# A change to a kernel

A Trainium2 kernel in raw Bass. Each change is traced through the code before it is run; then its result is given, and at the end why.

## The inputs

From the reference program:

~~~python
kernel_name = 'mk_gps_d1_gnn_r8_096f5d'
~~~

The reference program's inputs, by name, type and shape:

~~~text
x: float32 [1250, 512]
src: int32 [40000]
dst: int32 [40000]
L0_gnn_gate_W: float32 [512, 4]
L0_gnn_gate_b: float32 [4]
L0_gnn_Wl: float32 [4, 2, 512, 512]
L0_gnn_bl: float32 [4, 2, 512]
L0_gnn_Wr: float32 [4, 2, 512, 512]
L0_mix_ln1_g: float32 [2, 512]
L0_mix_ln1_b: float32 [2, 512]
L0_mix_ln2_g: float32 [2, 512]
L0_mix_ln2_b: float32 [2, 512]
L0_mix_Wq: float32 [2, 512, 512]
L0_mix_bq: float32 [2, 512]
L0_mix_Wk: float32 [2, 512, 512]
L0_mix_bk: float32 [2, 512]
L0_mix_Wv: float32 [2, 512, 512]
L0_mix_bv: float32 [2, 512]
L0_mix_Wo: float32 [2, 512, 512]
L0_mix_bo: float32 [2, 512]
L0_mix_proj: float32 [2, 256, 64]
L0_mix_W1: float32 [2, 512, 2048]
L0_mix_b1: float32 [2, 2048]
L0_mix_W2: float32 [2, 2048, 512]
L0_mix_b2: float32 [2, 512]
~~~

## The kernel

This version passes the check below. Parts that the changes do not touch are left out, as marked.

~~~python
from contextlib import ExitStack
import numpy as np
import concourse.bass as bass
from concourse import mybir
F32 = mybir.dt.float32
F32R = mybir.dt.float32r
F16 = mybir.dt.float16
BF16 = mybir.dt.bfloat16
I32 = mybir.dt.int32
ACT = mybir.ActivationFunctionType
ALU = mybir.AluOpType
X = mybir.AxisListType.X
MAX_REDUCE = bass.bass_isa.ReduceOp.max
N, D, E = 1250, 512, 40000
T = 10
P = N // T
K = D // 128
CHUNKS = ((0, 500), (500, 500), (1000, 250))
GROUPS3 = ((0, 4), (4, 8), (8, 10))
CE = 125
NC = E // CE
CQ, CR = 4, NC // 4
# ... lines 23 to 26 left out
GW = DG * T
# ... lines 28 to 32 left out
EXPERTS = 4
DEPTH, HEADS, DH, M = 2, 8, 64, 256
PAIRS = HEADS // 2
FF = 2048
FT = FF // 128
NORM = float(DH) ** -0.25
# ... lines 39 to 44 stand in the diff
class OnChip:
    pass
def tile(t):
    return slice(t * P, (t + 1) * P)
def emit_norm_stats(nc, vec, act_done, std_ready, seen, src, st, mv, rstd, std):
    for t in range(T):
        last = nc.vector.bn_stats(st[:, t, :], src[:, t, :])
    vec.drain()
    for t in range(T):
        last = nc.vector.bn_aggr(mv[:, t, :], st[:, t, :])
    last.then_inc(std_ready, 1)
    vec.wait_ge(act_done, seen)
    nc.vector.reciprocal(rstd[:], std[:])
    vec.drain()
def stage_normalise_and_index(nc, m, x, src, dst, xn_dram):
    with ExitStack() as ctx:
        def sb(name, shape, dt=F32):
            return ctx.enter_context(nc.sbuf_tensor(name, shape, dt))
        def sem(name):
            return ctx.enter_context(nc.semaphore(name))
        x_in = nc.alloc_sbuf_tensor_at("x_in", [P, T, D], F32, offset=m.at_parts)
        st = sb("st0", [P, T, 6])
        mv = sb("mv0", [P, T, 2])
        std = sb("std0", [P, T])
        rstd = sb("rstd0", [P, T])
        edge_i = sb("edge_i", [CR, 2, CQ, CE], I32)
        edge_f = sb("edge_f", [CR, 2, CQ, CE])
        src_tile = sb("src_tile", [CR, CQ, CE])
        src_row = sb("src_row", [CR, CQ, CE])
        key = sb("key", [CR, CQ, CE])
# ... lines 75 to 90 left out
        x_loaded = [sem("x_loaded0"), sem("x_loaded1")]
        edges_loaded = sem("edges_loaded")
        consts_made = sem("consts_made")
        ident_cleared = sem("ident_cleared")
        var_ready = sem("var_ready")
        std_made = sem("std_made")
        xn_ready = sem("xn_ready")
        xn_turned = sem("xn_turned")
        xnT_copied = sem("xnT_copied")
        keys_ready = sem("keys_ready")
        keys_turned = sem("keys_turned")
# ... lines 102 to 104 left out
        xv = x.rearrange("(t p) d -> p t d", p=P)
        H = T // 2
# ... lines 107 to 116 stand in the diff
            @block.gpsimd
            def _(pool):
                pool.memset(m.ident[:], 0.0).then_inc(ident_cleared, 1)
                pool.wait_ge(ident_cleared, 1)
                pool.affine_select(out=m.ident[:], in_=m.ident[:], compare_op=ALU.not_equal, fill=1.0,
# ... lines 122 to 124 left out
                pool.iota(step_i[:], pattern=[[0, CQ], [-B, CR // B]], base=-B, channel_multiplier=1).then_inc(consts_made, 1)
# ... lines 126 to 129 left out
                pool.partition_all_reduce(ends_all[:], ends[:], CR, MAX_REDUCE).then_inc(ends_global, 1)
            @block.scalar
            def _(act):
                act.wait_ge(consts_made, 7)
                act.wait_ge(var_ready, 1)
                nc.scalar.activation(std[:], mv[:, :, 1], ACT.Sqrt, bias=m.eps_col[0:P, :]).then_inc(std_made, 1)
                for t in range(T):
                    act.wait_ge(xn_turned, t + 1)
                    nc.scalar.activation(m.xnT[:, :, tile(t)],
                                         m.ps[:, t % 4, 0:D // 128 * P].rearrange("p (k n) -> p k n", k=K),
                                         ACT.Copy).then_inc(xnT_copied, 1)
# ... lines 141 to 152 stand in the diff
                nc.vector.tensor_scalar(src_tile[:], edge_f[:, 0], float(P), None, ALU.is_ge)
                for k in range(2, T):
                    vec.drain()
                    nc.vector.scalar_tensor_tensor(src_tile[:], edge_f[:, 0], float(k * P), src_tile[:], ALU.is_ge, ALU.add)
                vec.drain()
                nc.vector.scalar_tensor_tensor(src_row[:], src_tile[:], -float(P), edge_f[:, 0], ALU.mult, ALU.add)
                nc.vector.scalar_tensor_tensor(key[:], edge_f[:, 1], float(T), src_tile[:], ALU.mult, ALU.add)\
                    .then_inc(keys_ready, 1)
# ... lines 161 to 181 left out
                for n in range(2):
                    nc.vector.tensor_reduce(ends[:, n, :], cand[:, n].rearrange("p q g -> p g q"), X, ALU.max)\
                        .then_inc(ends_local, 1) if n else \
# ... lines 185 to 190 stand in the diff
                nc.vector.tensor_scalar(rng[:, 0], rng[:, 0], float(NB - 1), None, ALU.min)
                vec.drain()
                nc.vector.tensor_tensor(rng[:, 1], ends_all[0:1, 1], rng[:, 0], ALU.subtract)
# ... lines 194 to 210 left out
                vec.wait_ge(keys_turned, 1)
                nc.vector.tensor_copy(m.src_rowT[:], m.ps[0:CE, 4, 0:NC])
                nc.vector.tensor_copy(m.keyT[:], m.ps[0:CE, 5, 0:NC])
# ... lines 214 to 219 stand in the diff
                        pe.wait_ge(xnT_copied, t - 3)
                    for k in range(K):
# ... lines 222 to 232 stand in the diff
        def sb(name, shape, dt):
            return ctx.enter_context(nc.sbuf_tensor(name, shape, dt))
        def sem(name):
            return ctx.enter_context(nc.semaphore(name))
# ... lines 237 to 253 left out
        with nc.Block() as block:
# ... lines 255 to 283 left out
            def _(pe):
                pe.sem_inc(slots_free, SLOTS)
                pe.wait_ge(zeroed, 1)
                with pe.Fori(0, NG // BANKS) as turn:
                    for bank in range(BANKS):
                        g = turn * BANKS + bank
                        acc = m.ps[0:P, bank, 0:GW]
# ... lines 291 to 305 left out
            def _(act):
                act.sem_inc(banks_free, BANKS)
                with act.Fori(0, NC // R // 2) as pair:
                    for half in range(2):
# ... lines 310 to 313 left out
                        nc.scalar.activation(row_hot[:, bass.ds(r * R, R), :], off_squared[:, half], ACT.Relu,
                                             bias=m.ones[0:CE, 0:1], scale=-1.0).then_inc(rows_ready, 1)
                with act.Fori(0, NG // BANKS) as turn:
                    for bank in range(BANKS):
                        g = turn * BANKS + bank
                        act.wait_ge(group_counted, g + 1)
                        act.wait_ge(group_counted, 1)
# ... lines 321 to 327 stand in the diff
        def sem(name):
            return ctx.enter_context(nc.semaphore(name))
        gw = sb("gw", [128, K, EXPERTS])
        gb = sb("gb", [P, EXPERTS])
        lg = sb("lg", [P, T, EXPERTS])
        top = sb("top", [P, T])
        total = sb("total", [P, T])
        gates = sb("gates", [P, EXPERTS, T])
        rank = sb("rank", [P, EXPERTS, T])
# ... lines 337 to 347 stand in the diff
        gate_exp = sem("gate_exp")
# ... lines 349 to 352 left out
        mean_high = sem("mean_high")
# ... lines 354 to 381 stand in the diff
                                last = nc.tensor.matmul(m.ps[0:P, 3, t:t + 1], deg_part[:, tile(t)], m.ones[0:P, 0:1],
                                                        start=True, stop=True)
                            last.then_inc(deg_summed, 1)
                        if n >= RING:
                            pe.wait_ge(mean_ready, n - RING + 1)
# ... lines 387 to 392 left out
            def _(act):
# ... lines 394 to 397 left out
                for n, (f, (c0, cn)) in enumerate(SUMS):
                    act.wait_ge(mean_ready, n + 1)
                    nc.scalar.activation(m.parts[:, MEAN, 0, f, c0:c0 + cn], mean[:, n % 2, 0:cn], ACT.Copy).then_inc(mean_high, 1)
            @block.gpsimd
            def _(pool):
# ... lines 403 to 405 left out
                for n, (f, (c0, cn)) in enumerate(SUMS):
                    pool.wait_ge(mean_high, n + 1)
                    pool.tensor_tensor(m.parts[:, MEAN, 1, f, c0:c0 + cn], mean[:, n % 2, 0:cn],
                                       m.parts[:, MEAN, 0, f, c0:c0 + cn].bitcast(F32), ALU.subtract).then_inc(mean_low, 1)
            @block.vector
            def _(vec):
                nc.vector.tensor_reduce(deg_part[:], m.adjT[:, :, 0:N].rearrange("p s d -> p d s"), X, ALU.add)\
# ... lines 413 to 419 stand in the diff
                vec.drain()
                nc.vector.tensor_tensor(lg[:], lg[:], top[:].unsqueeze(2).to_broadcast([P, T, EXPERTS]), ALU.subtract)\
# ... lines 422 to 435 stand in the diff
                for i, (d0, dn) in enumerate(CHUNKS):
                    nc.vector.tensor_reduce(top_chunk[:, i:i + 1], m.ps[0:1, i, 0:dn], X, ALU.max)
# ... lines 438 to 441 left out
                for n, (f, (c0, cn)) in enumerate(SUMS):
# ... lines 443 to 445 left out
                    nc.vector.tensor_tensor(mean[:, n % 2, 0:cn], m.ps[:, 4 + n % RING, 0:cn], inv_row[:, c0:c0 + cn],
                                            ALU.mult).then_inc(mean_ready, 1)
# ... lines 448 to 455 left out
                for e in range(EXPERTS):
# ... lines 457 to 464 left out
                    nc.vector.scalar_tensor_tensor(m.gate[:, e, :], rank[:, e, :], 1.5, gates[:, e, :], ALU.is_lt, ALU.mult)
def emit_split_product(nc, out, lhs, rhs, first, last):
    lhs_high, lhs_low = lhs
    rhs_high, rhs_low = rhs
# ... lines 469 to 477 stand in the diff
    ORDER = (("first", 0), ("first", 1), ("second", 0), ("first", 2), ("second", 1), ("second", 2))
    with ExitStack() as ctx:
        def sb(name, shape, dt=F32):
            return ctx.enter_context(nc.sbuf_tensor(name, shape, dt))
        def sem(name):
            return ctx.enter_context(nc.semaphore(name))
# ... lines 484 to 486 left out
        bl1 = sb("bl1", [128, EXPERTS * K])
        bl2 = sb("bl2", [P, D])
        BLOCK_BYTES, G_BYTES = K * D * 4, T * D * 4
        at_h = -(-nc.sbuf_base // 64) * 64
# ... lines 491 to 503 stand in the diff
        g_in = place("g_in", [P, G_RING, D], F32, at_acc + G_BYTES)
        assert at_acc + G_BYTES + G_RING * D * 4 <= m.at_parts + 4 * K * N * 4
# ... lines 506 to 520 stand in the diff
            sem("g_high"), sem("g_low"), sem("out_summed"), sem("out_read"), sem("out_added"), sem("gnn_stored"))
        TILES = [range(*c) for c in GROUPS3]
        with nc.Block() as block:
            @block.sync
            def _(sp):
                def load_block(n):
                    W, layer = (Wl, Wr)[n % 2], n // 2 % 2
                    if n >= LAND:
                        sp.wait_ge(w_split, n - LAND + 1)
                    sp.dma_start(landing[:, n % LAND], W[n // 4, layer].rearrange("(k p) n -> p k n", p=128)).then_inc(landed[n % LAND], 16)
                def store(e, c):
                    for t in TILES[c]:
                        sp.wait_ge(g_staged, e * T + t + 1 + 2)
                        sp.dma_start(g_dram[e, t], staged[:, t % 2, 0]).then_inc(g_stored[t % 2], 16)
                        sp.wait_ge(u_staged, e * T + t + 1 + 2)
                        sp.dma_start(u_dram[e, t], staged[:, t % 2, 1]).then_inc(u_stored[t % 2], 16)
                def load_g(e, t):
                    n = e * T + t
                    if n >= G_RING:
                        sp.wait_ge(g_low, n - G_RING + 1)
                    sp.dma_start(g_in[:, n % G_RING], g_dram[e, t]).then_inc(g_loaded[n % G_RING], 16)
                def load_u(e, t):
                    n = e * T + t
# ... lines 544 to 551 stand in the diff
                load_block(3)
                for e in range(EXPERTS):
                    if e:
                        sp.wait_ge(bl2_used, e)
                    sp.dma_start(bl2[:], bl[e, 1].partition_broadcast(P)).then_inc(bl2_loaded, 16)
# ... lines 557 to 560 left out
                    if e == LAST:
                        sp.wait_ge(h_summed, EXPERTS * HN)
                        sp.dma_start(adj[:].bitcast(F32), adj_dram).then_inc(adj_loaded, 16)
                        for n in range(2):
# ... lines 565 to 571 stand in the diff
                    store(e, 2)
# ... lines 573 to 581 stand in the diff
                            load_g(e + 1, t)
                sp.wait_ge(out_added, EXPERTS * T)
                sp.dma_start(gnn_dram.rearrange("(t p) d -> p t d", p=P), acc[:]).then_inc(gnn_stored, 16)
# ... lines 585 to 646 left out
            def _(act):
                def weight_high(block_n, e):
                    n = block_n % 2
                    act.wait_ge(landed[n], e * 32 + 16 * (block_n // 2 + 1))
                    dst = (w1, w2)[block_n // 2 % 2]
                    nc.scalar.activation(dst[:, n, 0], landing[:, n], ACT.Copy).then_inc(w_high, 1)
                def hidden(e, c):
                    c0, cn = CHUNKS[c]
                    for f in range(K):
                        n = c * K + f
                        act.wait_ge(h_summed, e * HN + (n + 1))
# ... lines 658 to 661 left out
                def stage_g(e, c):
                    for t in TILES[c]:
# ... lines 664 to 669 stand in the diff
                    for layer, c in ORDER:
                        if layer == "first":
# ... lines 672 to 677 stand in the diff
                    act.wait_ge(u_summed, e * T + T)
# ... lines 679 to 682 left out
                weight_high(1, 0)
# ... lines 684 to 696 stand in the diff
                    n = block_n % 2
                    pool.wait_ge(w_high, e * 4 + (block_n + 1))
                    dst = (w1, w2)[block_n // 2 % 2]
                    pool.tensor_tensor(dst[:, n, 1], landing[:, n], dst[:, n, 0].bitcast(F32), ALU.subtract).then_inc(w_split, 1)
                def expert(e, last):
                    weight_low(2, e)
                    weight_low(3, e)
                    for c, (c0, cn) in enumerate(CHUNKS):
                        for f in range(K):
                            n = c * K + f
                            pool.wait_ge(h_high, e * HN + (n + 1))
                            pool.tensor_tensor(hT[:, c % 2, 1, f, 0:cn], tmp[:, n % 2, 0:cn], hT[:, c % 2, 0, f, 0:cn].bitcast(F32),
                                               ALU.subtract).then_inc(h_low, 1)
# ... lines 710 to 725 left out
            def _(vec):
# ... lines 727 to 731 left out
                with vec.Fori(0, EXPERTS) as e:
                    for layer, c in ORDER:
# ... lines 734 to 739 left out
                        else:
                            if c == 0:
                                vec.wait_ge(bl2_loaded, e * 16 + 16)
                            for t in TILES[c]:
                                vec.wait_ge(u_summed, e * T + (t + 1))
                                vec.wait_ge(u_stored[t % 2], e * (16 * T // 2) + 16 * (t // 2 + 1))
                                nc.vector.tensor_tensor(staged[:, t % 2, 1], m.ps[0:P, 4 + t % 2 * 2 + 1, :], bl2[:], ALU.add)\
# ... lines 747 to 754 stand in the diff
                        vec.wait_ge(out_summed, n + 1)
                        vec.wait_ge(u_loaded[n % U_RING], 16 * (n // U_RING + 1))
                        nc.vector.scalar_tensor_tensor(o[:, t % 2, :], m.ps[0:P, t % 2, :], m.inv_col[:, t:t + 1], u_in[:, n % U_RING],
                                                       ALU.mult, ALU.add).then_inc(out_read, 1)
                        vec.drain()
# ... lines 760 to 766 stand in the diff
    W1 = [4 + 2 * b for b in range(QUARTERS)]
    W2 = [5 + 2 * b for b in range(QUARTERS)]
    SLOT = [0, 1, 0, 1] + [0, 1, 2, 3] * (QUARTERS // 2)
    VW = DH + 1
    OUT_TILES = 512 // (2 * VW)
    CW = 6 * K + FT
    xm = m.xm
    with ExitStack() as ctx:
        def sb(name, shape, dt=F32):
            return ctx.enter_context(nc.sbuf_tensor(name, shape, dt))
        def sem(name):
            return ctx.enter_context(nc.semaphore(name))
# ... lines 779 to 792 left out
        st = sb("st1", [P, T, 6])
        mv = sb("mv1", [P, T, 2])
        std = sb("std1", [P, T])
        rstd = sb("rstd1", [P, T])
# ... lines 797 to 804 left out
        eps_feature = sb("eps_feature", [128, 1])
# ... lines 806 to 818 stand in the diff
        kp = place("kp", [P, 2, T, D], F32, at_kp)
        landing = place("landing", [128, K, D], F32, at_kp + 2 * SLOT_BYTES)
        v = place("v", [P, T, HEADS, VW], F32, at_v)
        o = place("o", [P, T, D], F32, at_o)
        z = o
# ... lines 824 to 830 stand in the diff
        var_ready, std_made, z_ready, y_turned = sem("var_ready1"), sem("std_made1"), sem("z_ready"), sem("y_turned")
# ... lines 832 to 841 left out
        wo_summed, wo_added, h_summed, ff_summed, ff_added = (
# ... lines 843 to 847 left out
        HQ = K * len(CHUNKS)
# ... lines 849 to 856 left out
        assert sorted(t for tiles in FEATURES_AT for t in tiles) == list(range(T)) and len(FEATURES_AT) == T + 2
        OUT_GROUPS = [(t, min(t + OUT_TILES, T)) for t in range(0, T, OUT_TILES)]
        NOG = PAIRS * len(OUT_GROUPS)
# ... lines 860 to 866 stand in the diff
                for i in range(DEPTH):
                    blocks = [w[a][i] for a in ("Wq", "Wk", "Wv", "Wo")]
                    for b in range(QUARTERS):
                        blocks += [w["W1"][i, :, b * D:(b + 1) * D], w["W2"][i, b * D:(b + 1) * D, :]]
                    for n, a in enumerate(blocks):
# ... lines 872 to 875 left out
                        sp.dma_start(landing[:], a.rearrange("(k p) n -> p k n", p=128)).then_inc(w_landed, 16)
                        if n == WQ:
# ... lines 878 to 880 left out
                            for c in range(2):
                                sp.dma_start(proj[:, :, c, :], pv).then_inc(proj_loaded, 16)
                            if i:
# ... lines 884 to 889 stand in the diff
                    return slots[SLOT[n]]
                def turn_rows(i, half):
                    for n, (k, (t0, t1)) in enumerate(TURNS):
# ... lines 893 to 1139 left out
            def _(vec):
# ... lines 1141 to 1145 left out
                    last = nc.vector.memset(halves[h * DH:(h + 1) * DH, h:h + 1], 0.5)
                last.then_inc(halves_ready, 1)
# ... lines 1148 to 1154 stand in the diff
                        nc.vector.bn_stats(st[:, t, :], xm[:, t, :])
                    vec.drain()
                    for t in range(t0, t1):
                        last = nc.vector.bn_aggr(mv[:, t, :], st[:, t, :])
                    last.then_inc(var_ready, 1)
                    vec.wait_ge(std_made, i * 6 + (half * 3 + g + 1))
                    nc.vector.reciprocal(rstd[:, t0:t1], std[:, t0:t1])
                    vec.drain()
                    for t in range(t0, t1):
                        nc.vector.tensor_scalar(z[:, t, :], xm[:, t, :], mv[:, t, 0:1], rstd[:, t:t + 1],
                                                ALU.subtract, ALU.mult).then_inc(z_ready, 1)
# ... lines 1166 to 1168 left out
                with vec.Fori(0, DEPTH) as i:
# ... lines 1170 to 1194 left out
                    for b in ATTENTION:
                        jk, jf = keys_of(b), features_of(b)
                        for s in range(T + 2):
# ... lines 1198 to 1216 left out
                            if b >= 0 and 0 <= t < T and (t % OUT_TILES == OUT_TILES - 1 or t == T - 1):
# ... lines 1218 to 1220 left out
                                ov = m.ps[0:P, 4 + group % 2, 0:n * 2 * VW].rearrange("p (t h c) -> p t h c", h=2, c=VW)
# ... lines 1222 to 1246 left out
                    for b in range(QUARTERS):
# ... lines 1248 to 1250 left out
                        for t in range(T):
                            vec.wait_ge(ff_summed, i * FT_ALL + (b * T + t + 1))
                            nc.vector.tensor_tensor(xm[:, t, :], xm[:, t, :], m.ps[0:P, t % 2, :], ALU.add).then_inc(ff_added, 1)
                        vec.drain()
            @block.gpsimd
            def _(pool):
                def weight_low(i, n):
                    pool.wait_ge(w_high, i * BLOCKS + n + 1)
                    pool.tensor_tensor(slots[SLOT[n]][:, 1], landing[:], slots[SLOT[n]][:, 0].bitcast(F32), ALU.subtract).then_inc(w_split, 1)
# ... lines 1260 to 1266 stand in the diff
                        split_low(i, n, yT[:, 1, k, t0 * P:t1 * P], yT[:, 0, k, t0 * P:t1 * P], (t1 - t0) * P)
                    weight_low(i, WK)
                    pool.wait_ge(rows_loaded, i * 48 + 48)
                    for t in range(T):
                        pool.tensor_tensor(xm[:, t, :], xm[:, t, :], rows[:, 1, :], ALU.add).then_inc(bo_added, 1)
# ... lines 1272 to 1286 left out
                    for t in range(T):
                        pool.tensor_tensor(xm[:, t, :], xm[:, t, :], rows[:, 2, :], ALU.add).then_inc(b2_added, 1)
                    for b in range(QUARTERS):
                        for c, (c0, cn) in enumerate(CHUNKS):
                            for f in range(K):
                                split_low(i, 2 * G + b * HQ + c * K + f, hT[:, 1, f, c0:c0 + cn], hT[:, 0, f, c0:c0 + cn], cn)
                            if c == 0:
# ... lines 1294 to 1309 stand in the diff
        rstd = sb("rstd2", [P, T])
        count_i = sb("count_i", [P, 2, DIGITS], I32)
        down = sb("down", [P, DIGITS])
        up = sb("up", [P, DIGITS])
# ... lines 1314 to 1324 left out
        result_i = sb("result_i", [P, T], I32)
        nibble_i = sb("nibble_i", [P, 2, T], I32)
# ... lines 1327 to 1351 stand in the diff
                nc.scalar.activation(std[:], mv[:, :, 1], ACT.Sqrt, bias=m.eps_col[0:P, :]).then_inc(std_made, 1)
            @block.vector
            def _(vec):
                v = nc.vector
# ... lines 1356 to 1372 stand in the diff
                for n, c in enumerate((MARK, SHL, SHR)):
                    v.tensor_scalar(flag[:, n, :], ln[:, :, c], 0.5, None, ALU.is_gt)
# ... lines 1375 to 1417 left out
                for a in range(2):
                    v.tensor_tensor(hot[:, :, a, :], hot[:, :, a, :], amp[:].unsqueeze(2).to_broadcast([P, T, DIGITS]), ALU.mult)
                vec.drain()
# ... lines 1421 to 1428 stand in the diff
    g_dram = nc.dram_tensor("g_dram", [EXPERTS, T, P, D], F32, kind="Internal").ap()
    u_dram = nc.dram_tensor("u_dram", [EXPERTS, T, P, D], F32, kind="Internal").ap()
    gnn_dram = nc.dram_tensor("gnn_dram", [N, D], F32, kind="Internal").ap()
    with ExitStack() as ctx:
        ctx.enter_context(nc.allow_non_contiguous_dma(reason="bias vectors, one feature per partition"))
        def sb(name, shape, dt=F32):
            return ctx.enter_context(nc.sbuf_tensor(name, shape, dt))
        m = OnChip()
        m.ps = ctx.enter_context(nc.psum_tensor("ps", [128, 8, 512], F32))
        m.ident = sb("ident", [128, 128])
        m.ones = sb("ones", [128, 128])
        m.eps_col = sb("eps_col", [128, 1])
# ... lines 1441 to 1446 stand in the diff
            m.at_parts = -(-nc.sbuf_base // 32) * 32
            m.parts = gsb("parts", [128, 2, 2, K, N], F32R)
            with ExitStack() as counting:
                def csb(name, shape, dt=F32):
                    return counting.enter_context(nc.sbuf_tensor(name, shape, dt))
                m.adjT = csb("adjT", [P, T, N])
                m.xnT = csb("xnT", [128, K, N])
                m.xn = csb("xn", [P, T, D])
                m.src_rowT = csb("src_rowT", [CE, NC])
                m.keyT = csb("keyT", [CE, NC])
                m.shift = csb("shift", [P, NG])
                m.hot = csb("hot", [P, GW], F16)
# ... lines 1459 to 1470 stand in the diff
def kernel(**inputs):
# ... lines 1472 to 1483 left out
~~~

## The check

Each version is built for the chip and then run in the instruction-level simulator with its race detector on. The run must end, and the outputs must be finite and agree with the reference within bounds. A version can fail by a data race, a semaphore race, a deadlock, NaN or inf, wrong values, a read of memory that it has not written, or a refusal by the build. The simulator fills memory that was never written with NaN and refuses most reads of bytes that still belong to an earlier tile.

## Change 1, to the kernel above

~~~diff
--- before.py
+++ after.py
@@ -39,6 +39,7 @@
 FEATURE_EPS = 1e-4
 LN_EPS = 1e-5
 XN, MEAN = 0, 1
+LAND = 2
 EXACT_COUNTS = 1 << 12
 FC, FCN = 5, 250
 FCT = FCN // P
@@ -107,10 +108,10 @@
         with nc.Block() as block:
             @block.sync
             def _(sp):
+                for n, a in enumerate((src, dst)):
+                    sp.dma_start(edge_i[:, n], a.rearrange("(q r e) -> r q e", q=CQ, e=CE)).then_inc(edges_loaded, 16)
                 for h in range(2):
                     sp.dma_start(x_in[:, h * H:(h + 1) * H, :], xv[:, h * H:(h + 1) * H, :]).then_inc(x_loaded[h], 16)
-                for n, a in enumerate((src, dst)):
-                    sp.dma_start(edge_i[:, n], a.rearrange("(q r e) -> r q e", q=CQ, e=CE)).then_inc(edges_loaded, 16)
                 sp.wait_ge(xn_ready, T)
                 sp.dma_start(xn_dram.rearrange("(t p) d -> p t d", p=P), m.xn[:]).then_inc(xn_stored, 16)
                 sp.wait_ge(xn_stored, 16)
@@ -141,12 +142,6 @@
             @block.vector
             def _(vec):
                 vec.wait_ge(consts_made, 7)
-                for h in range(2):
-                    vec.wait_ge(x_loaded[h], 16)
-                emit_norm_stats(nc, vec, std_made, var_ready, 1, x_in, st, mv, rstd, std)
-                for t in range(T):
-                    nc.vector.tensor_scalar(m.xn[:, t, :], x_in[:, t, :], mv[:, t, 0:1], rstd[:, t:t + 1],
-                                            ALU.subtract, ALU.mult).then_inc(xn_ready, 1)
                 vec.wait_ge(edges_loaded, 32)
                 nc.vector.tensor_copy(edge_f[:], edge_i[:])
                 vec.drain()
@@ -185,6 +180,12 @@
                         nc.vector.tensor_reduce(ends[:, n, :], cand[:, n].rearrange("p q g -> p g q"), X, ALU.max)
                 nc.vector.tensor_copy(m.shift[:], shift_i[:])
                 nc.vector.tensor_copy(m.hot[:], hot_i[:])
+                for h in range(2):
+                    vec.wait_ge(x_loaded[h], 16)
+                emit_norm_stats(nc, vec, std_made, var_ready, 1, x_in, st, mv, rstd, std)
+                for t in range(T):
+                    nc.vector.tensor_scalar(m.xn[:, t, :], x_in[:, t, :], mv[:, t, 0:1], rstd[:, t:t + 1],
+                                            ALU.subtract, ALU.mult).then_inc(xn_ready, 1)
                 vec.wait_ge(ends_global, 1)
                 nc.vector.tensor_scalar(rng[:, 0], ends_all[0:1, 0], -1.0, float(NB), ALU.mult, ALU.add)
                 vec.drain()
@@ -214,6 +215,11 @@
             @block.tensor
             def _(pe):
                 pe.wait_ge(consts_made, 7)
+                pe.wait_ge(keys_ready, 1)
+                for n, a in enumerate((src_row, key)):
+                    for q in range(CQ):
+                        last = nc.tensor.transpose(m.ps[0:CE, 4 + n, q * CR:(q + 1) * CR], a[:, q, :], m.ident[0:CR, 0:CR])
+                last.then_inc(keys_turned, 1)
                 for t in range(T):
                     pe.wait_ge(xn_ready, t + 1)
                     if t >= 4:
@@ -222,11 +228,6 @@
                         last = nc.tensor.transpose(m.ps[:, t % 4, k * P:(k + 1) * P], m.xn[:, t, k * 128:(k + 1) * 128],
                                                    m.ident[0:P, 0:P])
                     last.then_inc(xn_turned, 1)
-                pe.wait_ge(keys_ready, 1)
-                for n, a in enumerate((src_row, key)):
-                    for q in range(CQ):
-                        last = nc.tensor.transpose(m.ps[0:CE, 4 + n, q * CR:(q + 1) * CR], a[:, q, :], m.ident[0:CR, 0:CR])
-                last.then_inc(keys_turned, 1)
 def stage_count_edges(nc, m):
     LO, STEPS = (1 << LO_BITS) - 1, (1 << STEPS_BITS) - 1
     with ExitStack() as ctx:
@@ -321,7 +322,7 @@
                         nc.scalar.activation(m.adjT[:, :, bass.ds(g * DG, DG)],
                                              m.ps[0:P, bank, 0:GW].rearrange("p (d s) -> p s d", s=T),
                                              ACT.Copy).then_inc(banks_free, 1)
-def stage_gates_and_first_sum(nc, m, gate_W, gate_b, adj_dram):
+def stage_gates_and_first_sum(nc, m, gate_W, gate_b, adj_dram, Wl, Wr):
     with ExitStack() as ctx:
         def sb(name, shape, dt=F32):
             return ctx.enter_context(nc.sbuf_tensor(name, shape, dt))
@@ -337,11 +338,11 @@
         beats = sb("beats", [P, EXPERTS, T])
         deg_part = sb("deg_part", [P, N])
         inv_row = sb("inv_row", [128, N])
-        inv_tmp = sb("inv_tmp", [128, N])
         inv_ctmp = sb("inv_ctmp", [P, T])
         mean = sb("mean", [128, 2, CHUNKS[0][1]])
         top_chunk = sb("top_chunk", [1, len(CHUNKS)])
         top_all = sb("top_all", [1, 1])
+        assert nc.sbuf_base <= m.at_landing
         gate_loaded = sem("gate_loaded")
         gate_summed = sem("gate_summed")
         gate_shifted = sem("gate_shifted")
@@ -354,28 +355,32 @@
         mean_low = sem("mean_low")
         xn_high = sem("xn_high")
         adj_stored = sem("adj_stored")
+        GATES_AT = 64
         SUMS = [(f, chunk) for f in range(K) for chunk in CHUNKS]
-        RING = 3
+        RING = 4
         with nc.Block() as block:
             @block.sync
             def _(sp):
                 sp.dma_start(gw[:], gate_W.rearrange("(k p) e -> p k e", p=128)).then_inc(gate_loaded, 16)
                 sp.dma_start(gb[:], gate_b.partition_broadcast(P)).then_inc(gate_loaded, 16)
                 sp.dma_start(adj_dram, m.adjT[:]).then_inc(adj_stored, 16)
+                for n, W in enumerate((Wl, Wr)):
+                    sp.dma_start(m.landing[:, n], W[0, 0].rearrange("(k p) n -> p k n", p=128)).then_inc(m.landed[n], 16)
                 sp.wait_ge(adj_stored, 16)
             @block.tensor
             def _(pe):
                 pe.wait_ge(gate_loaded, 32)
                 for t in range(T):
                     for k in range(K):
-                        last = nc.tensor.matmul(m.ps[0:P, 7, t * EXPERTS:(t + 1) * EXPERTS], m.xnT[:, k, tile(t)], gw[:, k, :],
+                        last = nc.tensor.matmul(m.ps[0:P, 3, GATES_AT + t * EXPERTS:GATES_AT + (t + 1) * EXPERTS], m.xnT[:, k, tile(t)], gw[:, k, :],
                                                 start=(k == 0), stop=(k == K - 1))
                 last.then_inc(gate_summed, 1)
                 n = 0
                 for f in range(K):
                     for c0, cn in CHUNKS:
-                        if n == 3:
+                        if n == RING:
                             pe.wait_ge(deg_part_ready, 1)
+                            pe.wait_ge(gate_shifted, 1)
                             for i, (d0, dn) in enumerate(CHUNKS):
                                 nc.tensor.matmul(m.ps[:, i, 0:dn], m.ones[0:P, :], deg_part[:, d0:d0 + dn], start=True, stop=True)
                             for t in range(T):
@@ -413,7 +418,7 @@
                     .then_inc(deg_part_ready, 1)
                 vec.wait_ge(gate_loaded, 32)
                 vec.wait_ge(gate_summed, 1)
-                nc.vector.tensor_tensor(lg[:], m.ps[0:P, 7, 0:T * EXPERTS].rearrange("p (t e) -> p t e", e=EXPERTS),
+                nc.vector.tensor_tensor(lg[:], m.ps[0:P, 3, GATES_AT:GATES_AT + T * EXPERTS].rearrange("p (t e) -> p t e", e=EXPERTS),
                                         gb[:].unsqueeze(1).to_broadcast([P, T, EXPERTS]), ALU.add)
                 vec.drain()
                 nc.vector.tensor_reduce(top[:], lg[:], X, ALU.max)
@@ -422,14 +427,14 @@
                     .then_inc(gate_shifted, 1)
                 vec.wait_ge(deg_summed, 1)
                 for i, (d0, dn) in enumerate(CHUNKS):
-                    nc.vector.tensor_scalar(inv_tmp[:, d0:d0 + dn], m.ps[:, i, 0:dn], 1.0, None, ALU.max)
+                    nc.vector.tensor_scalar(inv_row[:, d0:d0 + dn], m.ps[:, i, 0:dn], 1.0, None, ALU.max)
                 nc.vector.tensor_scalar(inv_ctmp[:], m.ps[0:P, 3, 0:T], 1.0, None, ALU.max)
                 vec.drain()
-                nc.vector.reciprocal(inv_tmp[:], inv_tmp[:])
+                nc.vector.reciprocal(inv_row[:], inv_row[:])
                 nc.vector.reciprocal(inv_ctmp[:], inv_ctmp[:])
                 vec.drain()
                 for i, (d0, dn) in enumerate(CHUNKS):
-                    nc.vector.scalar_tensor_tensor(inv_row[:, d0:d0 + dn], m.ps[:, i, 0:dn], 0.0, inv_tmp[:, d0:d0 + dn],
+                    nc.vector.scalar_tensor_tensor(inv_row[:, d0:d0 + dn], m.ps[:, i, 0:dn], 0.0, inv_row[:, d0:d0 + dn],
                                                    ALU.is_gt, ALU.mult)
                 nc.vector.scalar_tensor_tensor(m.inv_col[:], m.ps[0:P, 3, 0:T], 0.0, inv_ctmp[:], ALU.is_gt, ALU.mult)
                 vec.drain()
@@ -469,9 +474,8 @@
     nc.tensor.matmul(out, lhs_high, rhs_high, start=first, stop=False)
     nc.tensor.matmul(out, lhs_high, rhs_low, start=False, stop=False)
     return nc.tensor.matmul(out, lhs_low, rhs_high, start=False, stop=last)
-def stage_experts(nc, m, Wl, bl, Wr, adj_dram, g_dram, u_dram, gnn_dram):
-    LAND = 2
-    G_RING = U_RING = 4
+def stage_experts(nc, m, x, Wl, bl, Wr, xn_dram, adj_dram, g_dram, u_dram, gnn_dram):
+    G_RING, U_RING = 4, 3
     NC3 = len(CHUNKS)
     HN = K * NC3
     LAST = EXPERTS - 1
@@ -491,13 +495,17 @@
         at_g = at_h + 2 * 2 * K * CHUNKS[0][1] * 4
         at_w1 = at_g + 4 * BLOCK_BYTES
         at_land = at_w1 + 4 * BLOCK_BYTES
+        assert at_land <= m.at_landing
+        at_land = m.at_landing
+        at_w1 = at_land - 4 * BLOCK_BYTES
+        at_g = at_w1 - 4 * BLOCK_BYTES
         assert at_g + 4 * G_BYTES <= at_land + LAND * BLOCK_BYTES and 2 * G_BYTES >= 4 * BLOCK_BYTES
         def place(name, shape, dt, offset):
             return nc.alloc_sbuf_tensor_at(name, shape, dt, offset=offset)
         hT = place("hT", [128, 2, 2, K, CHUNKS[0][1]], F32R, at_h)
         w2 = place("w2", [128, 2, 2, K, D], F32R, at_g)
         w1 = place("w1", [128, 2, 2, K, D], F32R, at_w1)
-        landing = place("w_landing", [128, LAND, K, D], F32, at_land)
+        landing = m.landing
         adj = place("adj", [P, T, N], F32R, m.at_parts)
         at_acc = m.at_parts + -(-T * N * 4 // 64) * 64
         acc = place("acc", [P, T, D], F32, at_acc)
@@ -506,15 +514,18 @@
         g = [place(f"g{n}", [P, 2, T, D], F32R, at_g + (1 - n) * 2 * G_BYTES) for n in range(2)]
         u_in = place("u_in", [P, U_RING, D], F32, at_h)
         o = place("o_gnn", [P, 2, D], F32, at_h + U_RING * D * 4)
+        m.at_xm = at_h + (U_RING + 2) * D * 4
+        m.xm = place("xm", [P, T, D], F32, m.at_xm)
+        assert m.at_xm + T * D * 4 <= at_g
         bl1_loaded, bl1_turned, bl1_ready, bl2_loaded, bl2_used = (
             sem("bl1_loaded"), sem("bl1_turned"), sem("bl1_ready"), sem("bl2_loaded"), sem("bl2_used"))
-        landed = [sem("landed0"), sem("landed1")]
+        landed = m.landed
         w_high, w_split = sem("e_high"), sem("e_split")
         h_summed, h_exact, h_high, h_low = sem("h_summed"), sem("h_exact_ready"), sem("h_high"), sem("h_low")
         g_summed, g_staged, u_summed, u_staged = sem("g_summed"), sem("g_staged"), sem("u_summed"), sem("u_staged")
         g_stored = [sem("g_stored0"), sem("g_stored1")]
         u_stored = [sem("u_stored0"), sem("u_stored1")]
-        adj_loaded = sem("adj_loaded")
+        adj_loaded, x_loaded = sem("adj_loaded"), sem("x_loaded")
         g_loaded = [sem(f"g_loaded{n}") for n in range(G_RING)]
         u_loaded = [sem(f"u_loaded{n}") for n in range(U_RING)]
         g_high, g_low, out_summed, out_read, out_added, gnn_stored = (
@@ -544,8 +555,6 @@
                     if n >= U_RING:
                         sp.wait_ge(out_added, n - U_RING + 1)
                     sp.dma_start(u_in[:, n % U_RING], u_dram[e, t]).then_inc(u_loaded[n % U_RING], 16)
-                load_block(0)
-                load_block(1)
                 for e in range(EXPERTS):
                     sp.dma_start(bl1_rows[e * K:(e + 1) * K, :], bl[e, 0].rearrange("(k p) -> k p", p=128)).then_inc(bl1_loaded, 16)
                 load_block(2)
@@ -565,7 +574,11 @@
                             sp.wait_ge(g_stored[n], 16 * (T // 2) + 16)
                         for t in range(G_RING):
                             load_g(0, t)
+                        sp.dma_start(acc[:], x.rearrange("(t p) d -> p t d", p=P)).then_inc(x_loaded, 16)
                     store(e, 1)
+                    if e == LAST:
+                        for t in range(G_RING, T):
+                            load_g(0, t)
                     if e < LAST:
                         load_block(4 * e + 6)
                         load_block(4 * e + 7)
@@ -573,9 +586,9 @@
                 for n in range(2):
                     sp.wait_ge(g_stored[n], 16 * (EXPERTS * T // 2) + 16)
                     sp.wait_ge(u_stored[n], 16 * (EXPERTS * T // 2) + 16)
-                for t in range(G_RING, T):
-                    load_g(0, t)
                 for e in range(EXPERTS):
+                    if e == 1:
+                        sp.dma_start(m.xm[:], xn_dram.rearrange("(t p) d -> p t d", p=P)).then_inc(m.xm_loaded, 16)
                     for t in range(T):
                         load_u(e, t)
                         if e < LAST:
@@ -664,6 +677,10 @@
                         act.wait_ge(g_summed, e * T + (t + 1))
                         act.wait_ge(g_stored[t % 2], e * (16 * T // 2) + 16 * (t // 2 + 1))
                         nc.scalar.activation(staged[:, t % 2, 0], m.ps[0:P, 4 + t % 2 * 2, :], ACT.Copy).then_inc(g_staged, 1)
+                def split_g(e, t):
+                    n = e * T + t
+                    act.wait_ge(g_loaded[n % G_RING], 16 * (n // G_RING + 1))
+                    nc.scalar.activation(g[e % 2][:, 0, t, :], g_in[:, n % G_RING], ACT.Copy).then_inc(g_high, 1)
                 def expert(e, last):
                     weight_high(2, e)
                     weight_high(3, e)
@@ -672,6 +689,9 @@
                             hidden(e, c)
                         else:
                             stage_g(e, c)
+                            if last and c == 1:
+                                for t in range(T):
+                                    split_g(0, t)
                         if (layer, c) == ("first", 2) and not last:
                             weight_high(4, e)
                             weight_high(5, e)
@@ -684,13 +704,11 @@
                 with act.Fori(0, LAST) as e:
                     expert(e, False)
                 expert(LAST, True)
-                for e in range(EXPERTS):
+                for e in range(1, EXPERTS):
                     if e >= 2:
                         act.wait_ge(out_summed, (e - 1) * T)
                     for t in range(T):
-                        n = e * T + t
-                        act.wait_ge(g_loaded[n % G_RING], 16 * (n // G_RING + 1))
-                        nc.scalar.activation(g[e % 2][:, 0, t, :], g_in[:, n % G_RING], ACT.Copy).then_inc(g_high, 1)
+                        split_g(e, t)
             @block.gpsimd
             def _(pool):
                 def weight_low(block_n, e):
@@ -747,8 +765,7 @@
                                     .then_inc(u_staged, 1)
                     vec.drain().then_inc(bl2_used, 1)
                 vec.sem_inc(out_read, 2)
-                nc.vector.memset(acc[:], 0.0)
-                vec.drain()
+                vec.wait_ge(x_loaded, 16)
                 for e in range(EXPERTS):
                     for t in range(T):
                         n = e * T + t
@@ -760,7 +777,7 @@
                         nc.vector.tensor_scalar(o[:, t % 2, :], o[:, t % 2, :], 0.0, m.gate[:, e, t:t + 1], ALU.max, ALU.mult)
                         vec.drain()
                         nc.vector.tensor_tensor(acc[:, t, :], acc[:, t, :], o[:, t % 2, :], ALU.add).then_inc(out_added, 1)
-def stage_mixer(nc, m, w, xn_dram):
+def stage_mixer(nc, m, w, gnn_dram):
     WQ, WK, WV, WO = range(4)
     QUARTERS = FF // D
     BLOCKS = 4 + 2 * QUARTERS
@@ -806,13 +823,15 @@
         SLOT_BYTES, KP_BYTES, V_BYTES = 2 * K * D * 4, T * D * 4, T * HEADS * VW * 4
         at_y = -(-nc.sbuf_base // 64) * 64
         at_qk = at_y + 2 * K * N * 4
-        at_kp = at_qk + 2 * K * N * 4
-        at_v = at_kp + 2 * KP_BYTES
+        at_v = m.at_xm + T * D * 4
         at_o = at_v + V_BYTES
+        at_kp = at_o + KP_BYTES
+        assert at_qk + 2 * K * N * 4 <= m.at_xm and at_kp + 2 * KP_BYTES <= nc.sbuf_top
         assert 2 * SLOT_BYTES + K * D * 4 <= 2 * KP_BYTES and 2 * SLOT_BYTES <= V_BYTES + KP_BYTES and SLOT_BYTES <= V_BYTES
         def place(name, shape, dt, offset):
             return nc.alloc_sbuf_tensor_at(name, shape, dt, offset=offset)
         yT = place("yT", [128, 2, K, N], F32R, at_y)
+        m.gnn = place("gnn", [P, T, D], F32, at_y)
         qT = place("qT", [128, K, N], F32, at_qk)
         kT = place("kT", [128, K, N], F32, at_qk + K * N * 4)
         hT = place("hidT", [128, 2, K, N], F32R, at_qk)
@@ -824,7 +843,7 @@
         squares = [place(f"squares{n}", [128, N], F32, at_o + n * (T * D * 4 // PAIRS // 32 * 32)) for n in range(PAIRS)]
         assert T * D * 4 // PAIRS // 32 * 32 >= N * 4
         slots = [place(f"wslot{n}", [128, 2, K, D], F32R, (at_kp if n < 2 else at_v) + n % 2 * SLOT_BYTES) for n in range(4)]
-        x_loaded, cols_loaded, rows_loaded, proj_loaded = sem("xm_loaded"), sem("cols_loaded"), sem("rows_loaded"), sem("proj_loaded")
+        cols_loaded, rows_loaded, proj_loaded = sem("cols_loaded"), sem("rows_loaded"), sem("proj_loaded")
         w_landed, w_high, w_split = sem("w_landed"), sem("w_high"), sem("w_split")
         cols_turned, layer_cols_ready = sem("cols_turned"), sem("layer_cols_ready")
         proj_turned, projT_ready, halves_ready = sem("proj_turned"), sem("projT_ready"), sem("halves_ready")
@@ -860,7 +879,6 @@
         with nc.Block() as block:
             @block.sync
             def _(sp):
-                sp.dma_start(xm[:], xn_dram.rearrange("(t p) d -> p t d", p=P)).then_inc(x_loaded, 16)
                 for n, a in enumerate(("ln1_g", "ln1_b", "ln2_g", "ln2_b", "bq", "bk")):
                     sp.dma_start(col_rows[n * DEPTH * K:(n + 1) * DEPTH * K, :], w[a].rearrange("l (k p) -> (l k) p", p=128)).then_inc(cols_loaded, 16)
                 sp.dma_start(col_rows[6 * DEPTH * K:, :], w["b1"].rearrange("l (f p) -> (l f) p", p=128)).then_inc(cols_loaded, 16)
@@ -884,6 +902,8 @@
                                 sp.wait_ge(b2_added, i * T)
                             for j, r in enumerate(("bv", "bo", "b2")):
                                 sp.dma_start(rows[:, j], w[r][i].partition_broadcast(P)).then_inc(rows_loaded, 16)
+                sp.wait_ge(h_summed, DEPTH * QUARTERS * HQ)
+                sp.dma_start(m.gnn[:], gnn_dram.rearrange("(t p) d -> p t d", p=P)).then_inc(m.gnn_loaded, 16)
             @block.tensor
             def _(pe):
                 def parts(n):
@@ -1148,7 +1168,7 @@
                 vec.wait_ge(cols_turned, 1)
                 nc.vector.tensor_copy(all_cols[:], m.ps[:, 6, 0:DEPTH * CW])
                 vec.drain()
-                vec.wait_ge(x_loaded, 16)
+                vec.wait_ge(m.xm_loaded, 16)
                 def norm_group(i, half, g):
                     t0, t1 = GROUPS3[g]
                     for t in range(t0, t1):
@@ -1260,7 +1280,7 @@
                 def split_low(i, n, dst, high, width):
                     pool.wait_ge(high_ready, i * SPLITS + n + 1)
                     pool.tensor_tensor(dst, tmp[:, n % 2, 0:width], high.bitcast(F32), ALU.subtract).then_inc(low_ready, 1)
-                pool.wait_ge(x_loaded, 16)
+                pool.wait_ge(m.xm_loaded, 16)
                 for i in range(DEPTH):
                     weight_low(i, WQ)
                     for n, (k, (t0, t1)) in enumerate(TURNS):
@@ -1294,16 +1314,16 @@
                                 weight_low(i, W2[b])
                             if c == 2 and b + 1 < QUARTERS:
                                 weight_low(i, W1[b + 1])
-def stage_shift_unit(nc, m, x, gnn_dram, out):
+def stage_shift_unit(nc, m, out):
     MARK, SHL, SHR, LO, DIGITS, OUT = 0, 39, 40, 64, 16, 128
+    WIDE = OUT + 2 * DIGITS
     with ExitStack() as ctx:
         def sb(name, shape, dt=F32):
             return ctx.enter_context(nc.sbuf_tensor(name, shape, dt))
         def sem(name):
             return ctx.enter_context(nc.semaphore(name))
-        y = sb("y", [P, T, D])
-        gnn = sb("gnn", [P, T, D])
-        ln = sb("ln", [P, T, D])
+        y = m.xm
+        ln = nc.alloc_sbuf_tensor_at("ln", [P, T, D], F32, offset=m.at_xm + T * D * 4)
         st = sb("st2", [P, T, 6])
         mv = sb("mv2", [P, T, 2])
         std = sb("std2", [P, T])
@@ -1327,25 +1347,27 @@
         nibble = sb("nibble", [P, 2, T])
         amp = sb("amp", [P, T])
         hot = sb("hot2", [P, T, 2, DIGITS])
-        x_loaded, gnn_loaded = sem("y_loaded"), sem("gnn_loaded")
         counts_made, var_ready, std_made = sem("counts_made"), sem("var_ready2"), sem("std_made2")
-        out_ready, out_stored = sem("out_ready"), sem("out_stored")
-        xv = x.rearrange("(t p) d -> p t d", p=P)
+        ln_ready, wide_ready, narrow_ready, out_stored = (
+            sem("ln_ready"), sem("wide_ready"), sem("narrow_ready"), sem("out_stored"))
         ov = out.rearrange("(t p) d -> p t d", p=P)
         with nc.Block() as block:
             @block.sync
             def _(sp):
-                sp.dma_start(y[:], xv).then_inc(x_loaded, 16)
-                sp.dma_start(gnn[:], gnn_dram.rearrange("(t p) d -> p t d", p=P)).then_inc(gnn_loaded, 16)
                 for h in range(2):
                     a, b = h * T // 2, (h + 1) * T // 2
-                    sp.wait_ge(out_ready, b)
-                    sp.dma_start(ov[:, a:b, :], ln[:, a:b, :]).then_inc(out_stored, 16)
-                sp.wait_ge(out_stored, 32)
+                    sp.wait_ge(wide_ready, b)
+                    sp.dma_start(ov[:, a:b, WIDE:], ln[:, a:b, WIDE:]).then_inc(out_stored, 16)
+                sp.wait_ge(narrow_ready, 1)
+                sp.dma_start(ov[:, :, 0:WIDE], ln[:, :, 0:WIDE]).then_inc(out_stored, 16)
+                sp.wait_ge(out_stored, 48)
             @block.gpsimd
             def _(pool):
                 pool.iota(count_i[:, 0], pattern=[[-1, DIGITS]], base=DIGITS, channel_multiplier=0).then_inc(counts_made, 1)
                 pool.iota(count_i[:, 1], pattern=[[1, DIGITS]], base=0, channel_multiplier=0).then_inc(counts_made, 1)
+                for t in range(T):
+                    pool.wait_ge(ln_ready, t + 1)
+                    pool.tensor_tensor(ln[:, t, WIDE:], ln[:, t, WIDE:], y[:, t, WIDE:], ALU.add).then_inc(wide_ready, 1)
             @block.scalar
             def _(act):
                 act.wait_ge(var_ready, 1)
@@ -1356,17 +1378,13 @@
                 vec.wait_ge(counts_made, 2)
                 v.tensor_copy(down[:], count_i[:, 0])
                 v.tensor_copy(up[:], count_i[:, 1])
-                vec.wait_ge(x_loaded, 16)
-                vec.wait_ge(gnn_loaded, 16)
+                vec.wait_ge(m.gnn_loaded, 16)
                 for t in range(T):
-                    v.tensor_tensor(y[:, t, :], y[:, t, :], gnn[:, t, :], ALU.add)
-                vec.drain()
-                for t in range(T):
-                    v.tensor_tensor(y[:, t, :], y[:, t, :], m.xm[:, t, :], ALU.add)
+                    v.tensor_tensor(y[:, t, :], y[:, t, :], m.gnn[:, t, :], ALU.add)
                 vec.drain()
                 emit_norm_stats(nc, vec, std_made, var_ready, 1, y, st, mv, rstd, std)
                 for t in range(T):
-                    v.tensor_scalar(ln[:, t, :], y[:, t, :], mv[:, t, 0:1], rstd[:, t:t + 1], ALU.subtract, ALU.mult)
+                    v.tensor_scalar(ln[:, t, :], y[:, t, :], mv[:, t, 0:1], rstd[:, t:t + 1], ALU.subtract, ALU.mult).then_inc(ln_ready, 1)
                 vec.drain()
                 v.scalar_tensor_tensor(first[:].rearrange("p t a d -> p t (a d)"), ln[:, :, LO:LO + 3 * DIGITS], 0.5,
                                        ln[:, :, LO:LO + 3 * DIGITS], ALU.is_gt, ALU.bypass)
@@ -1421,8 +1439,7 @@
                 v.tensor_tensor(ln[:, :, OUT:OUT + 2 * DIGITS], ln[:, :, OUT:OUT + 2 * DIGITS],
                                 hot[:].rearrange("p t a d -> p t (a d)"), ALU.add)
                 vec.drain()
-                for t in range(T):
-                    v.tensor_tensor(ln[:, t, :], ln[:, t, :], y[:, t, :], ALU.add).then_inc(out_ready, 1)
+                v.tensor_tensor(ln[:, :, 0:WIDE], ln[:, :, 0:WIDE], y[:, :, 0:WIDE], ALU.add).then_inc(narrow_ready, 1)
 def gps_block(nc, a, out):
     xn_dram = nc.dram_tensor("xn_dram", [N, D], F32, kind="Internal").ap()
     adj_dram = nc.dram_tensor("adj_dram", [P, T, N], F32, kind="Internal").ap()
@@ -1441,6 +1458,11 @@
         m.inv_col = sb("inv_col", [P, T])
         m.gate = sb("gate", [P, EXPERTS, T])
         m.top_degree = sb("top_degree", [1, 1], I32)
+        m.landed = [ctx.enter_context(nc.semaphore(f"landed{n}")) for n in range(LAND)]
+        m.gnn_loaded = ctx.enter_context(nc.semaphore("gnn_loaded"))
+        m.xm_loaded = ctx.enter_context(nc.semaphore("xm_loaded"))
+        m.at_landing = nc.sbuf_top // 32 * 32 - LAND * K * D * 4
+        m.landing = nc.alloc_sbuf_tensor_at("landing_blocks", [128, LAND, K, D], F32, offset=m.at_landing)
         with ExitStack() as graph:
             def gsb(name, shape, dt=F32):
                 return graph.enter_context(nc.sbuf_tensor(name, shape, dt))
@@ -1459,12 +1481,11 @@
                 m.ranges = csb("ranges", [1, NG], I32)
                 stage_normalise_and_index(nc, m, a["x"], a["src"], a["dst"], xn_dram)
                 stage_count_edges(nc, m)
-                stage_gates_and_first_sum(nc, m, a["L0_gnn_gate_W"], a["L0_gnn_gate_b"], adj_dram)
+                stage_gates_and_first_sum(nc, m, a["L0_gnn_gate_W"], a["L0_gnn_gate_b"], adj_dram, a["L0_gnn_Wl"], a["L0_gnn_Wr"])
             nc.disable_value_cache = True
-            stage_experts(nc, m, a["L0_gnn_Wl"], a["L0_gnn_bl"], a["L0_gnn_Wr"], adj_dram, g_dram, u_dram, gnn_dram)
-        m.xm = sb("xm", [P, T, D])
-        stage_mixer(nc, m, {k[len("L0_mix_"):]: v for k, v in a.items() if k.startswith("L0_mix_")}, xn_dram)
-        stage_shift_unit(nc, m, a["x"], gnn_dram, out)
+            stage_experts(nc, m, a["x"], a["L0_gnn_Wl"], a["L0_gnn_bl"], a["L0_gnn_Wr"], xn_dram, adj_dram, g_dram, u_dram, gnn_dram)
+        stage_mixer(nc, m, {k[len("L0_mix_"):]: v for k, v in a.items() if k.startswith("L0_mix_")}, gnn_dram)
+        stage_shift_unit(nc, m, out)
 _INS = ["x", "src", "dst", "L0_gnn_gate_W", "L0_gnn_gate_b", "L0_gnn_Wl", "L0_gnn_bl", "L0_gnn_Wr", "L0_mix_ln1_g", "L0_mix_ln1_b",
         "L0_mix_ln2_g", "L0_mix_ln2_b", "L0_mix_Wq", "L0_mix_bq", "L0_mix_Wk", "L0_mix_bk", "L0_mix_Wv", "L0_mix_bv",
         "L0_mix_Wo", "L0_mix_bo", "L0_mix_proj", "L0_mix_W1", "L0_mix_b1", "L0_mix_W2", "L0_mix_b2"]
~~~

### Trace

**Step 1. Hunks in order.**
- Constants: `LAND = 2` becomes global.
- Index stage: SP loads edges before x. The vector norm block moves after the `m.hot` copy. PE key transposes (banks 4, 5) precede the xn transposes (banks 0 to 3).
- Gates stage: `inv_tmp` goes. Logits move to bank 3, columns 64 to 103. `RING` is 4. The degree sums move to n == 4 behind `gate_shifted`. SP loads `m.landing`, incrementing `m.landed`.
- Experts: `U_RING` 3, layout counted down from `m.at_landing`, `xm` placed and loaded here, `acc` seeded with x, expert 0's g split early.
- Mixer: new order of `v`, `o`, `kp`. `gnn` is loaded over `yT`.
- Shift unit: y is `m.xm`, `ln` is placed, the final add and store are divided at column 160.

**Step 2. Index stage order: can the moved waits form a cycle?**
Vector now needs `edges_loaded` 32, then `x_loaded[h]` 16. SP issues both before waiting `xn_ready`. PE waits `keys_ready`, which vector raises before the norm block. ACT waits `var_ready`, which comes from the norm block and needs no PE. `keys_turned` is awaited after vector has issued all xn. Every wait points backward. The removed block had `x_loaded` waits; they travel with it. Banks 4, 5 are read after `keys_turned` while xn uses banks 0 to 3, so the engines stay on different banks.

**Step 3. Gates in bank 3.**
Ten logit groups each run k = 0..3 with `start=(k == 0)`. A start clears only has_written bits over the bank and quadrants, not data, as the Trainium skill states for PSUM; each group is complete before the next begins, so finished columns survive. Vector reads the logits into `lg`, drains, and later increments `gate_shifted`. PE waits `gate_shifted` at n == 4 before writing the degree columns 0 to 9 of bank 3. That orders the vector read before the PE write.

**Step 4. RING = 4.**
n = 0..3 land in banks 4 to 7 by `4 + n % RING`. Bank 7 no longer holds logits. At n = 4 the degree matmuls are issued first, then `mean_ready` 1 is awaited; vector gets `deg_summed` and can produce mean 0. At n = 11 the wait is 8, bank 7, last written at n = 7. `gate_shifted` precedes vector's `deg_summed` wait, so no cycle. PE's sum output lines are left out.

**Step 5. inv_row in place.**
Max writes it, drain, reciprocal over itself, drain, then `scalar_tensor_tensor` over itself with the same elements. Each pair has a `vec.drain()` between. Values equal the earlier form.

**Step 6. Early landing.**
The two blocks are 8192 bytes each, at the top of SBUF. `assert nc.sbuf_base <= m.at_landing` guards the gates-stage tensors; its total cannot be formed because several sizes are left out. ACT's `weight_high` waits `landed[n]` 16 in the next block, and the semaphores belong to the outer context. Later loads wait `w_split`. Counts stay e*32 + 16 or 32.

**Step 7. Expert layout.**
From `at_g`: w2 0..32768, w1 32768..65536, landing 65536..81920. Four G_BYTES are 81920, which meets the assert exactly. g[0] covers 40960..81920, high half 40960..61440 and low half 61440..81920. g[1] covers 0..40960.

**Step 8. Does the early `split_g(0, t)` overwrite weights in use?**
It runs after `stage_g(LAST, 1)`, which waits `g_summed` through tile 7. In ORDER all "first" products precede ("second", 1), and the Trainium skill says matmuls complete in program order, so w1 has been read. w2 is still needed for ("second", 2), but g[0] starts 8192 bytes above its end. Landing blocks 14 and 15 were consumed by ACT and Pool at the start of that expert, and Pool writes the low half after `g_high`. g[1] waits for `u_summed` at the end of `expert`.

**Step 9. Deadlock in that interleaving?**
SP finishes `store(3, 1)`, then load_g(0, 4) waits `g_low` 1. ACT, having staged tile 7, splits t = 0 from the ring already loaded; Pool subtracts. At t = 9 the load waits `g_low` 6, given by splits 0 to 5. Then SP does `store(3, 2)` while ACT stages tiles 8 and 9. Tiles 8 and 9 on PE reuse banks of staged 6 and 7. Even a Pool wait for all `u_summed` in its left-out lines would be met, since neither tile needs ACT's later staging to be summed. Expert 0's g_dram stores were awaited with `16 * (T // 2) + 16`.

**Step 10. acc, u_in, xm.**
The x load to `acc` follows `h_summed` EXPERTS*HN, so parts is no longer read; vector waits `x_loaded` 16. The region ends 50048 + 20480 + 8192 = 78720 above `at_parts`, under 80000. u slots n % 3 wait `out_added` n - 2: n = 3 waits 1, n = 39 waits 37. `o` occupies 6144..10240 above `at_h`, xm 10240..30720, below `at_g`. Its load follows the complete u_stored waits, so hT is dead. `m.xm_loaded` gates both first users printed in the mixer.

**Step 11. Mixer placement.**
v, o, kp end at at_xm + 20480 + 20800 + 20480 + 40960, or at_h + 112960, within the experts' at_h + 113920 or more. Slots 2, 3 take 32768 of v plus o, still adjacent. The lower assert compares with left-out sizes.

**Step 12. gnn over yT.**
SP waits all hidden sums, DEPTH * QUARTERS * 12, the last readers of yT, before loading. The shift stage allocates small tensors from the base again. Could they reach `at_y`? No assert prevents it. The shift tensors printed are at most [P, T, 2, 16], 1280 bytes, besides left-out ones; the mixer tensors below `at_y` include three 2048-byte rows and a double tmp. The full totals are left out, so this stays the least closed point, though overlap is not shown.

**Step 13. Shift unit.**
y += gnn waits `gnn_loaded`. `ln` sits on dead v bytes and is written before being read. Pool changes columns 160 up after `ln_ready`; vector's printed later accesses stay in 64..111 and 128..159, then 0..159. Stores take `wide_ready` 5 and 10, `narrow_ready` 1; 48 is three stores. Pool operands are SBUF. The sum x + gnn + xn path is all included: x in `acc`, the mixer result in xm.

**Step 14. Weighing.**
No printed line shows an unordered access or a cycle. The riskiest access is the early g[0] write over w1, closed by `act.wait_ge(g_summed, ...)`. Residual doubt rests on unseen sizes: the asserts and the unguarded gnn bytes. The forecast is a pass.

Verdict before the run: it passes the check (chance of passing: 77 in 100).

### Result

The version passed the check.

## Why change 1 passed

A near version read memory that it had not written, or went out of bounds:

~~~text
RuntimeError: Attempt to read data for sbuf tensor w_landing_1604 (id: 76) accessed memory that's potentially conflicting with
  - first_landing_1212 (line 343, 
~~~

From that version to this one:

~~~diff
--- before.py
+++ after.py
@@ -341,5 +341,4 @@
         inv_ctmp = sb("inv_ctmp", [P, T])
         mean = sb("mean", [128, 2, CHUNKS[0][1]])
-        landing = nc.alloc_sbuf_tensor_at("first_landing", [128, LAND, K, D], F32, offset=m.at_landing)
         top_chunk = sb("top_chunk", [1, len(CHUNKS)])
         top_all = sb("top_all", [1, 1])
@@ -367,5 +366,5 @@
                 sp.dma_start(adj_dram, m.adjT[:]).then_inc(adj_stored, 16)
                 for n, W in enumerate((Wl, Wr)):
-                    sp.dma_start(landing[:, n], W[0, 0].rearrange("(k p) n -> p k n", p=128)).then_inc(m.landed[n], 16)
+                    sp.dma_start(m.landing[:, n], W[0, 0].rearrange("(k p) n -> p k n", p=128)).then_inc(m.landed[n], 16)
                 sp.wait_ge(adj_stored, 16)
             @block.tensor
@@ -507,5 +506,5 @@
         w2 = place("w2", [128, 2, 2, K, D], F32R, at_g)
         w1 = place("w1", [128, 2, 2, K, D], F32R, at_w1)
-        landing = place("w_landing", [128, LAND, K, D], F32, at_land)
+        landing = m.landing
         adj = place("adj", [P, T, N], F32R, m.at_parts)
         at_acc = m.at_parts + -(-T * N * 4 // 64) * 64
@@ -1464,4 +1463,5 @@
         m.xm_loaded = ctx.enter_context(nc.semaphore("xm_loaded"))
         m.at_landing = nc.sbuf_top // 32 * 32 - LAND * K * D * 4
+        m.landing = nc.alloc_sbuf_tensor_at("landing_blocks", [128, LAND, K, D], F32, offset=m.at_landing)
         with ExitStack() as graph:
             def gsb(name, shape, dt=F32):
~~~

The change starts the first two weight loads one stage early: the gates stage writes `m.landing[:, n]`, and `weight_high` in the experts stage reads `landing[:, n]`. The place where this most easily breaks is the identity of the tensor across the two stages. Here it holds: `m.landing` is allocated once in `gps_block`, and `landing = m.landing` gives the experts that same tensor.

The near version wrote a tensor `first_landing` and then placed a second tensor, `w_landing`, at `at_land`, which equals `m.at_landing`. The bytes were the same. The message names exactly this pair: a read of `w_landing_1604` touches memory potentially conflicting with `first_landing_1212`. The deciding rule is the checker's, stated under "The check": most reads of bytes that still belong to an earlier tile are refused, as this one was. The semaphore count could not help, because the fault was ownership and not order.

The order is kept by `then_inc(m.landed[n], 16)` and ACT's `act.wait_ge(landed[n], ...)` on the same semaphores. `assert nc.sbuf_base <= m.at_landing` bounds the gates tensors below the blocks. `m.xm` and `m.gnn` keep the same discipline: each is loaded and read under one handle. Whether the near version's bytes would have been right on a chip was not run.

The trace in hindsight. The forecast was right, but step 6 closed the early landing with semaphores and an assert; it never tested that writer and reader share one tensor, which the near version shows to be decisive.

Step 6 is false in "Counts stay e*32 + 16 or 32": `weight_high(4, e)` and `weight_high(5, e)` wait e*32 + 48. Step 13 is false in "stay in 64..111 and 128..159, then 0..159": `ln[:, :, c]` also reads columns 0, 39 and 40 before the final add, still below 160.

Steps 6, 11 and 12 rested on left-out sizes. The pass settles, for the simulator, that the asserts hold and that no refused overlap of `m.gnn` occurs.

To carry over. When a load moves into an earlier stage, check that the later reader uses the very tensor the load wrote, since the simulator refuses most reads, through a second tensor at the same offset, of bytes that the first tensor wrote, even when the semaphores are right. Placing a second tensor there is not itself refused: `w2` and `g[1]` both start at `at_g` in the version that passed.
